# A change to a kernel

A Trainium2 kernel in Tile. Each change is traced through the code before it is run; then its result is given, and at the end why.

## The inputs

From the reference program:

~~~python
kernel_name = 'mk_flamingo_gated_d2_seqx_r8_9b3e4b'
~~~

The reference program's inputs, by name, type and shape:

~~~text
x: float32 [16, 128, 256]
ctx_2048: float32 [16, 128, 256]
mask_BxS2_if1: int32 [16, 128]
g_xattn: float32 [2]
g_ffn: float32 [2]
L0_xattn_ln_w: float32 [256]
L0_xattn_ln_b: float32 [256]
L0_xattn_wq: float32 [2048, 256]
L0_xattn_wq_scale: float32 []
L0_xattn_q_in_scale: float32 [256]
L0_xattn_wqx: float32 [2048, 256]
L0_xattn_wqx_scale: float32 []
L0_xattn_qx_in_scale: float32 [256]
L0_xattn_wk: float32 [1024, 256]
L0_xattn_wk_scale: float32 []
L0_xattn_k_in_scale: float32 [256]
L0_xattn_wv: float32 [1024, 256]
L0_xattn_wv_scale: float32 []
L0_xattn_v_in_scale: float32 [256]
L0_xattn_w_kv_x: float32 [2048, 256]
L0_xattn_qln_w: float32 [128]
L0_xattn_qln_b: float32 [128]
L0_xattn_kln_w: float32 [128]
L0_xattn_kln_b: float32 [128]
L0_xattn_qxln_w: float32 [128]
L0_xattn_qxln_b: float32 [128]
L0_xattn_kxln_w: float32 [128]
L0_xattn_kxln_b: float32 [128]
L0_xattn_wproj: float32 [256, 4096]
L0_xattn_proj_w_scale: float32 []
L0_xattn_proj_in_scale: float32 []
L0_xattn_proj_smooth: float32 [4096]
L0_ffn_gate_w: float32 [704, 256]
L0_ffn_up_w: float32 [704, 256]
L0_ffn_down_w: float32 [256, 704]
L0_ffn_gate_s: float32 [704]
L0_ffn_up_s: float32 [704]
L0_ffn_down_s: float32 [256]
L1_xattn_w_q: float32 [256, 256]
L1_xattn_w_k: float32 [64, 256]
L1_xattn_w_v: float32 [64, 256]
L1_xattn_w_o: float32 [256, 256]
L1_xattn_b_o: float32 [256]
L1_ffn_w_gate: float32 [256, 8]
L1_ffn_w1: float32 [8, 256, 1024]
L1_ffn_w2: float32 [8, 1024, 256]
~~~

## The kernel

This version passes the check below.

~~~python
import math
from contextlib import ExitStack
import concourse.bass as bass
import concourse.tile as tile
from concourse import mybir
from concourse.masks import make_identity
from concourse._compat import with_exitstack
F32 = mybir.dt.float32
F32R = mybir.dt.float32r
BF16 = mybir.dt.bfloat16
U16 = mybir.dt.uint16
I32 = mybir.dt.int32
AF = mybir.ActivationFunctionType
ALU = mybir.AluOpType
AX = mybir.AxisListType
P = 128
B = 16
DM = 256
KD = DM // P
EPS = 1e-5
FP8_MAX = 448.0
NEG = -1e30
C_LNW, C_LNB, C_IN, C_QLN, C_SM, C_GS, C_US, NVEC = 0, 2, 4, 12, 20, 52, 58, 64
S_WQ, S_WK, S_WV, S_WQX, S_WP, S_PIN, S_G, NSC = 0, 1, 2, 3, 4, 5, 6, 10
K_Q, K_K, K_V, K_QX = 0, 1, 2, 3
@with_exitstack
def flamingo_kernel(
    ctx: ExitStack,
    tc: tile.TileContext,
    x_in: bass.AP,
    ctxT: bass.AP,
    mask: bass.AP,
    vecs: bass.AP,
    scalars: bass.AP,
    wqT: bass.AP,
    wqxT: bass.AP,
    wkT: bass.AP,
    wvT: bass.AP,
    wkvxT: bass.AP,
    wprojT: bass.AP,
    gateT: bass.AP,
    upT: bass.AP,
    downT: bass.AP,
    down_s: bass.AP,
    aqT: bass.AP,
    akT: bass.AP,
    avT: bass.AP,
    aoT: bass.AP,
    b_o: bass.AP,
    w_gate: bass.AP,
    w1: bass.AP,
    w2: bass.AP,
    out: bass.AP,
):
    nc = tc.nc
    NI = upT.shape[1]
    NE = w_gate.shape[1]
    FF = w1.shape[2]
    CAP = B * P // NE
    NH, NG, HD = 32, 8, 8
    const = ctx.enter_context(tc.tile_pool(name="const", bufs=1))
    small = ctx.enter_context(tc.tile_pool(name="small", bufs=3))
    psum0 = ExitStack()
    psum = psum0.enter_context(tc.tile_pool(name="psum", bufs=2, space=bass.MemoryType.PSUM))
    dram = ctx.enter_context(tc.tile_pool(name="dram", bufs=1, space=bass.MemoryType.DRAM))
    def ps(tag, shape, bufs):
        return psum.tile(shape, F32, tag=tag, name=f"ps_{tag}", bufs=bufs)
    def ps_mm(shape):
        return ps("mm", shape, 2)
    def ps_tr(shape):
        return ps("tr", shape, 2)
    def ps_sc(shape):
        return ps("sc", shape, 2)
    def ps_pv(shape):
        return ps("pv", shape, 1)
    def ps_acc(shape):
        return ps("acc", shape, 1)
    def wait_for(ins, other, reason):
        tc.add_manual_dep(
            ins.ins, other.ins.name,
            mybir.DependencyInfo(mybir.DependencyClass.Sync, mybir.DependencyReason.DATA),
            reason=reason,
        )
    def kpn(ap):
        return ap.rearrange("(k p) n -> p k n", p=P)
    vec = const.tile([P, NVEC], F32, name="vec")
    sc = const.tile([P, NSC], F32, name="sc")
    nc.sync.dma_start(out=vec, in_=vecs)
    nc.sync.dma_start(out=sc, in_=scalars.partition_broadcast(P))
    ident = const.tile([P, P], F32, name="ident")
    make_identity(nc, ident)
    r_in = const.tile([P, 8], F32, name="r_in")
    nc.vector.reciprocal(r_in, vec[:, C_IN : C_IN + 8])
    r_sm = const.tile([P, 32], F32, name="r_sm")
    nc.vector.reciprocal(r_sm, vec[:, C_SM : C_SM + 32])
    tg = const.tile([P, 4], F32, name="tg")
    nc.scalar.activation(tg, sc[:, S_G : S_G + 4], AF.Tanh)
    projsc = const.tile([P, 1], F32, name="projsc")
    nc.vector.tensor_tensor(projsc, sc[:, S_WP : S_WP + 1], sc[:, S_PIN : S_PIN + 1], ALU.mult)
    nc.vector.tensor_tensor(projsc, projsc, tg[:, 0:1], ALU.mult)
    def layer_norm(pool, rows, y=None):
        n = len(rows)
        st = small.tile([P, n, 6], F32, tag="ln_st", name="ln_st")
        mv = small.tile([P, n, 2], F32, tag="ln_mv", name="ln_mv")
        if y is None:
            y = pool.tile([P, n, DM], F32, tag="ln_y", name="ln_y")
        for j, r in enumerate(rows):
            nc.vector.bn_stats(st[:, j, :], r)
            nc.vector.bn_aggr(mv[:, j, :], st[:, j, :])
        v = small.tile([P, n], F32, tag="ln_v", name="ln_v")
        nc.vector.tensor_scalar(v, mv[:, :, 1], EPS, None, ALU.add)
        rstd = rsqrt(small, v, n, "ln", 2)
        for j, r in enumerate(rows):
            nc.vector.tensor_scalar(
                y[:, j, :], r, mv[:, j, 0:1], rstd[:, j : j + 1], ALU.subtract, ALU.mult
            )
        return y
    def transposed(pool, y, n, tag):
        t = pool.tile([P, KD, n * P], F32, tag=tag, name=tag)
        for k in range(KD):
            pt = ps_tr([P, n, P])
            for j in range(n):
                nc.tensor.transpose(pt[:, j, :], y[:, j, k * P : (k + 1) * P], ident)
            nc.any.tensor_copy(t[:, k, :], pt.rearrange("p n t -> p (n t)"))
        return t
    SCALE0 = 1.0 / math.sqrt(P)
    NST = 512
    wsc = const.tile([P, 8], F32, name="wsc")
    for kind in range(4):
        nc.vector.tensor_scalar(
            wsc[:, 2 * kind : 2 * kind + 2], vec[:, C_IN + 2 * kind : C_IN + 2 * kind + 2],
            sc[:, kind : kind + 1], None, ALU.mult,
        )
    hv = const.tile([P, 8], F32, name="hv")
    nc.vector.tensor_copy(hv, vec[:, C_QLN : C_QLN + 8])
    for c in (0, 4):
        nc.vector.tensor_scalar(hv[:, c : c + 2], hv[:, c : c + 2], SCALE0, None, ALU.mult)
    def rsqrt(pool, v, n, tag, bufs):
        r = pool.tile([P, n], F32, tag=f"{tag}_r", name=f"{tag}_r", bufs=bufs)
        a = pool.tile([P, n], F32, tag=f"{tag}_a", name=f"{tag}_a", bufs=bufs)
        nc.scalar.activation(a, v, AF.Ln)
        nc.scalar.activation(r, a, AF.Exp, scale=-0.5)
        nc.vector.tensor_tensor(a, r, r, ALU.mult)
        nc.vector.tensor_tensor(a, a, v, ALU.mult)
        nc.vector.tensor_scalar(a, a, -0.5, 1.5, ALU.mult, ALU.add)
        nc.vector.tensor_tensor(r, r, a, ALU.mult)
        return r
    act_set = nc.scalar.preload_act_table_set("natural_log_exp_and_others")
    tc.keep_in_program_order(act_set)
    def split(st, scale, hi, lo):
        if scale is None:
            nc.scalar.copy(hi, st)
            nc.vector.tensor_tensor(lo, st, hi.bitcast(F32), ALU.subtract)
        else:
            nc.scalar.activation(hi, st, AF.Copy, scale=scale)
            nc.vector.scalar_tensor_tensor(
                lo, st, scale, hi.bitcast(F32), ALU.mult, ALU.subtract
            )
    def center(st, dst):
        nh = NST // P
        sh = st.rearrange("p (h d) -> p h d", d=P)
        mean = small.tile([P, nh], F32, tag="wmean", name="wmean")
        nc.vector.tensor_reduce(mean, sh, AX.X, ALU.add)
        nc.vector.tensor_scalar(mean, mean, 1.0 / P, None, ALU.mult)
        nc.gpsimd.tensor_tensor(
            dst.rearrange("p (h d) -> p h d", d=P), sh,
            mean[:, :, None].to_broadcast([P, nh, P]), ALU.subtract,
        )
    def e4m3(dsts, y, pool):
        n = y.shape[1]
        e = pool.tile([P, n], BF16, tag="e8_e", name="e8_e")
        t = pool.tile([P, n], BF16, tag="e8_t", name="e8_t")
        nc.vector.tensor_scalar(y, y, FP8_MAX, -FP8_MAX, ALU.min, ALU.max)
        nc.vector.tensor_scalar(
            e.bitcast(U16), y.bitcast(U16), 0x7F80, None, ALU.bitwise_and
        )
        nc.vector.tensor_scalar(e, e, 2.0**-6, 24.0, ALU.max, ALU.mult)
        nc.vector.tensor_tensor(t, y, e, ALU.add)
        def last():
            at = 0
            for dst in dsts:
                part = slice(at, at + dst.shape[1])
                nc.gpsimd.tensor_tensor(dst, t[:, part], e[:, part], ALU.subtract)
                at += dst.shape[1]
        return last
    xqx = dram.tile([B, P, KD * P], F32, name="xqx")
    x1 = dram.tile([B, P, DM], F32, name="x1")
    NU = 2 * B
    xp = ctx.enter_context(tc.tile_pool(name="xp", bufs=1, side="right"))
    x = []
    with (
        tc.tile_pool(name="w0", bufs=1, side="right") as wp,
        tc.tile_pool(name="a0", bufs=2, reuse_waits="tile") as ap,
    ):
        wt = {}
        wpr = {}
        def load_split(kind, src, c):
            for k in range(KD):
                st = ap.tile([P, NST], F32, tag="stage", name="stage", bufs=3)
                nc.sync.dma_start(
                    out=st, in_=src[k * P : (k + 1) * P, c * NST : (c + 1) * NST]
                )
                scale = wsc[:, 2 * kind + k : 2 * kind + k + 1]
                if kind != K_V:
                    center(st, st)
                slot = "q" if kind == K_QX else "qkv"[kind]
                hi, lo = (
                    (xp if i and slot != "q" else wp).tile(
                        [P, NST], F32R, tag=f"w{slot}{i}{k}{c}", name=f"w{slot}{i}{k}{c}"
                    )
                    for i in range(2)
                )
                split(st, scale, hi, lo)
                wt[kind, 0, k, c], wt[kind, 1, k, c] = hi, lo
        def load_kvx(c, kv):
            for k in range(KD):
                slot = "kv"[kv]
                t = wp.tile([P, NST], F32, tag=f"w{slot}0{k}{c}", name=f"wx{slot}{k}{c}")
                c0 = kv * 1024 + c * NST
                nc.sync.dma_start(out=t, in_=wkvxT[k * P : (k + 1) * P, c0 : c0 + NST])
                if kv == 0:
                    center(t, t)
                wt["kvx", kv, k, c] = t
        def load_proj(cross, q):
            n = NST // DM
            dst = wp.tile([P, 4, 2, DM], F32R, tag=f"wp{q}", name=f"wp{q}")
            for c in range(0, 4, n):
                h0 = 16 * cross + 4 * q + c
                st = ap.tile([P, n, DM], F32, tag="stage", name="stage", bufs=3)
                nc.sync.dma_start(out=st, in_=kpn(wprojT)[:, h0 : h0 + n, :])
                split(st, None, dst[:, c : c + n, 0, :], dst[:, c : c + n, 1, :])
            wpr[cross, q] = dst
        norms = {}
        def stats(g):
            xg = ap.tile([P, 4, DM], F32, tag="xg", name="xg", bufs=1)
            nc.sync.dma_start(
                out=xg, in_=x_in[4 * g : 4 * g + 4].rearrange("b s d -> s b d")
            )
            mv = small.tile([P, 4, 2], F32, tag="mv0", name="mv0", bufs=2)
            for j in range(4):
                stx = small.tile([P, 6], F32, tag="st0", name="st0")
                nc.vector.bn_stats(stx, xg[:, j, :])
                nc.vector.bn_aggr(mv[:, j, :], stx)
            v1 = small.tile([P, 4], F32, tag="v1", name="v1", bufs=1)
            nc.vector.tensor_scalar(v1, mv[:, :, 1], EPS, None, ALU.add)
            r1 = rsqrt(small, v1, 4, "x1", 1)
            v2 = small.tile([P, 4], F32, tag="v2", name="v2", bufs=1)
            nc.vector.tensor_tensor(v2, r1, r1, ALU.mult)
            nc.vector.tensor_tensor(v2, v2, mv[:, :, 1], ALU.mult)
            nc.vector.tensor_scalar(v2, v2, EPS, None, ALU.add)
            r2 = rsqrt(small, v2, 4, "x2", 1)
            rr = small.tile([P, 4], F32, tag="rr", name="rr", bufs=2)
            nc.vector.tensor_tensor(rr, r1, r2, ALU.mult)
            for j in range(4):
                norms[4 * g + j] = (xg[:, j, :], mv[:, j, 0:1], rr[:, j : j + 1])
        class Unit:
            def __init__(self, u):
                self.b = u % B
                self.cross = u // B
                self.raws = {}
                self.qT = {}
                self.sc = {}
                self.e = {}
                self.eT = {}
                self.pv = {}
                self.cat = {}
                self.pm = {}
            def load(self):
                b = self.b
                if self.cross:
                    cx = ap.tile([P, KD, P], F32, tag="ctx", name="ctx")
                    nc.sync.dma_start(out=cx, in_=kpn(ctxT)[:, :, b * P : (b + 1) * P])
                    xx = ap.tile([P, KD * P], F32R, tag="xx", name="xx")
                    nc.sync.dma_start(out=xx.bitcast(F32), in_=xqx[b])
                    self.kv_lhs = [cx[:, k, :] for k in range(KD)]
                    self.q_lhs = [xx[:, k * P : (k + 1) * P] for k in range(KD)]
            def prep_norm(self):
                if self.cross:
                    return
                xb, mean, rr = norms[self.b]
                xh = ap.tile([P, DM], F32, tag="xh", name="xh")
                nc.vector.tensor_scalar(xh, xb, mean, rr, ALU.subtract, ALU.mult)
                self.xh = xh
            def prep_tr(self):
                if self.cross:
                    return
                lnT = ap.tile([P, KD, P], F32, tag="lnT", name="lnT")
                pt = ps_tr([P, KD, P])
                for k in range(KD):
                    nc.tensor.transpose(pt[:, k, :], self.xh[:, k * P : (k + 1) * P], ident)
                for k in range(KD):
                    nc.vector.tensor_scalar(
                        lnT[:, k, :], pt[:, k, :], vec[:, C_LNW + k : C_LNW + k + 1],
                        vec[:, C_LNB + k : C_LNB + k + 1], ALU.mult, ALU.add,
                    )
                self.lnT = lnT
            def prep_scale(self):
                if self.cross:
                    return
                y = ap.tile([P, 8, P], BF16, tag="in_y", name="in_y", bufs=1)
                nc.gpsimd.tensor_tensor(
                    y.rearrange("p (i k) t -> p i k t", k=KD),
                    self.lnT[:, None, :, :].to_broadcast([P, 4, KD, P]),
                    r_in.rearrange("p (i k) -> p i k", k=KD)[:, :, :, None].to_broadcast(
                        [P, 4, KD, P]
                    ),
                    ALU.mult,
                )
                self.y = y
            def prep_round(self):
                if self.cross:
                    return
                xs = ap.tile([P, 6 * P], F32R, tag="xs", name="xs")
                xx = ap.tile([P, KD * P], F32R, tag="xx", name="xx")
                self.last = e4m3([xs, xx], self.y.rearrange("p i t -> p (i t)"), ap)
                self.xs, self.xx = xs, xx
            def prep_last(self):
                if self.cross:
                    return
                self.last()
                nc.sync.dma_start(out=xqx[self.b], in_=self.xx.bitcast(F32))
                lhs = [
                    [self.xs[:, (2 * kind + k) * P : (2 * kind + k + 1) * P] for k in range(KD)]
                    for kind in range(3)
                ]
                self.q_lhs, self.k_lhs, self.v_lhs = lhs[K_Q], lhs[K_K], lhs[K_V]
            def project(self, blk):
                if self.cross and not 2 <= blk <= 5:
                    kv, c = divmod(blk, 6)
                    ops = [(self.kv_lhs[k], wt["kvx", kv, k, c]) for k in range(KD)]
                else:
                    if 2 <= blk <= 5:
                        kind, c, lhs = (K_QX if self.cross else K_Q), blk - 2, self.q_lhs
                    elif blk < 2:
                        kind, c, lhs = K_K, blk, self.k_lhs
                    else:
                        kind, c, lhs = K_V, blk - 6, self.v_lhs
                    ops = [(lhs[k], wt[kind, i, k, c]) for i in range(2) for k in range(KD)]
                pm = ps_mm([P, 512])
                for i, (l, r) in enumerate(ops):
                    nc.tensor.matmul(pm, l, r, start=(i == 0), stop=(i == len(ops) - 1))
                self.pm[blk] = pm
            def evict(self, blk):
                pm = self.pm.pop(blk)
                if blk >= 6:
                    if blk == 6:
                        self.vt = ap.tile([P, 1024], F32, tag="vt", name="vt")
                    c = blk - 6
                    nc.scalar.copy(self.vt[:, c * 512 : (c + 1) * 512], pm)
                    return
                raw = ap.tile([P, 4, P], F32, tag="raw", name="raw", bufs=9)
                nc.scalar.copy(raw.rearrange("p h d -> p (h d)"), pm)
                self.raws[blk] = raw
            def bn(self, blk):
                if blk >= 6:
                    return
                if blk == 0:
                    self.st = small.tile([P, 24, 6], F32, tag="q_st", name="q_st", bufs=2)
                for j in range(4):
                    nc.vector.bn_stats(self.st[:, 4 * blk + j, :], self.raws[blk][:, j, :])
            def rstd(self):
                st = self.st
                var = small.tile([P, 24], F32, tag="q_var", name="q_var", bufs=1)
                dif = small.tile([P, 24], F32, tag="q_dif", name="q_dif", bufs=1)
                nc.vector.tensor_tensor(dif, st[:, :, 1], st[:, :, 4], ALU.subtract)
                nc.vector.scalar_tensor_tensor(dif, dif, 0.25, dif, ALU.mult, ALU.mult)
                nc.vector.scalar_tensor_tensor(
                    var, st[:, :, 2], P * EPS, st[:, :, 5], ALU.add, ALU.add
                )
                nc.vector.scalar_tensor_tensor(var, var, 1.0 / P, dif, ALU.mult, ALU.add)
                self.r = rsqrt(small, var, 24, "q", 2)
            def mult_q(self, c):
                self.mult(c + 2)
            def heads_q(self, c):
                self.heads(c + 2)
            def mult(self, blk):
                src = self.raws[blk]
                nc.gpsimd.tensor_tensor(
                    src, src, self.r[:, 4 * blk : 4 * blk + 4, None].to_broadcast([P, 4, P]),
                    ALU.mult,
                )
            def heads(self, blk):
                src = self.raws.pop(blk)
                pt = ps_tr([P, 4, P])
                for j in range(4):
                    nc.tensor.transpose(pt[:, j, :], src[:, j, :], ident)
                if blk < 2:
                    if blk == 0:
                        self.kT = ap.tile([P, 8, P], F32, tag="kT", name="kT")
                    dst = self.kT[:, 4 * blk : 4 * blk + 4, :]
                else:
                    dst = ap.tile([P, 4, P], F32, tag="qT", name="qT")
                    self.qT[blk - 2] = dst
                col = (4 if self.cross else 0) + (2 if blk < 2 else 0)
                nc.scalar.activation(
                    dst, pt, AF.Identity, scale=hv[:, col : col + 1], bias=hv[:, col + 1 : col + 2]
                )
            def scores(self, c):
                qT = self.qT.pop(c)
                pscore = ps_sc([P, 4, P])
                for j in range(4):
                    nc.tensor.matmul(
                        pscore[:, j, :], qT[:, j, :], self.kT[:, 2 * c + j // 2, :],
                        start=True, stop=True,
                    )
                self.sc[c] = pscore
            def top(self, c):
                mx = small.tile([P, 4], F32, tag="mx", name="mx")
                nc.vector.tensor_reduce(mx, self.sc[c], AX.X, ALU.max, negate=True)
                self.mx = mx
            def exp(self, c):
                pscore = self.sc.pop(c)
                sums = small.tile([P, 4], F32, tag="sums", name="sums")
                e = ap.tile([P, 4, P], F32, tag="e", name="e", bufs=3)
                for j in range(4):
                    nc.scalar.activation(
                        e[:, j, :], pscore[:, j, :], AF.Exp, bias=self.mx[:, j : j + 1],
                        accum_out=sums[:, j : j + 1],
                    )
                self.e[c] = (e, sums)
            def recip(self, c):
                sums = self.e[c][1]
                nc.vector.reciprocal(sums, sums)
            def divide(self, c):
                e, sums = self.e[c]
                nc.gpsimd.tensor_tensor(
                    e, e, sums[:, :, None].to_broadcast([P, 4, P]), ALU.mult
                )
            def probs(self, c):
                e, _ = self.e.pop(c)
                pt = ps_tr([P, 4, P])
                for j in range(4):
                    nc.tensor.transpose(pt[:, j, :], e[:, j, :], ident)
                eT = ap.tile([P, 4, P], F32, tag="eT", name="eT")
                nc.scalar.copy(eT, pt)
                self.eT[c] = eT
            def values(self, c):
                eT = self.eT.pop(c)
                pv = ps_pv([P, 4, P])
                for g in range(2):
                    gg = 2 * c + g
                    nc.tensor.matmul(
                        pv[:, 2 * g : 2 * g + 2, :], self.vt[:, gg * P : (gg + 1) * P],
                        eT[:, 2 * g : 2 * g + 2, :], start=True, stop=True,
                    )
                self.pv[c] = pv
            def smooth(self, c):
                pv = self.pv.pop(c)
                if c % 2 == 0:
                    self.cy = ap.tile([P, 8, P], BF16, tag="cat_y", name="cat_y")
                h0 = 16 * self.cross + 4 * c
                nc.vector.tensor_tensor(
                    self.cy[:, 4 * (c % 2) : 4 * (c % 2) + 4, :], pv,
                    r_sm[:, h0 : h0 + 4, None].to_broadcast([P, 4, P]), ALU.mult,
                )
            def quant(self, c):
                if c % 2 == 0:
                    return
                cat = ap.tile([P, 8, P], F32R, tag="cat", name="cat")
                self.clast = e4m3(
                    [cat.rearrange("p h s -> p (h s)")],
                    self.cy.rearrange("p h s -> p (h s)"), ap,
                )
                self.cat[c // 2] = cat
            def quant_last(self, c):
                if c % 2 == 1:
                    self.clast()
            def output(self, c):
                if c == 0:
                    self.acc = ps_acc([P, 2 * DM])
                    self.xb = ap.tile([P, DM], F32, tag="xb", name="xb")
                    src = x1[self.b] if self.cross else x_in[self.b]
                    nc.sync.dma_start(out=self.xb, in_=src)
                for j in range(4):
                    h = 4 * c + j
                    nc.tensor.matmul(
                        self.acc, self.cat[c // 2][:, h % 8, :], wpr[self.cross, c][:, j, :, :],
                        start=(h == 0), stop=(h == 15),
                    )
            def residual(self):
                xb = to = self.xb
                if self.cross:
                    if self.b % 2 == 0:
                        slot = f"w{'kv'[self.b // 8]}1{self.b // 4 % 2}{self.b // 2 % 2}"
                        pair = xp.tile([P, 2, DM], F32, tag=slot, name="x")
                        x.extend([pair[:, 0, :], pair[:, 1, :]])
                    to = x[self.b]
                for i in range(2):
                    nc.vector.scalar_tensor_tensor(
                        to, self.acc[:, i * DM : (i + 1) * DM], projsc, xb if i == 0 else to,
                        ALU.mult, ALU.add,
                    )
                if not self.cross:
                    nc.sync.dma_start(out=x1[self.b], in_=xb)
        units = [Unit(u) for u in range(NU)]
        loads = {}
        def at(n, f, *args):
            loads.setdefault(n, []).append((f, args))
        for c in range(2):
            at(-8, load_split, K_K, wkT, c)
            at(-6, load_split, K_Q, wqT, c)
            at(-5, load_split, K_Q, wqT, c + 2)
            at(-4, load_split, K_V, wvT, c)
            at(4 * B - 8 + c, load_kvx, c, 0)
            at(4 * B - 7 + c, load_split, K_QX, wqxT, c)
            at(4 * B - 6 + c, load_split, K_QX, wqxT, c + 2)
            at(4 * B - 4 + c, load_kvx, c, 1)
        for q in range(4):
            at(-2 + q // 2, load_proj, 0, q)
            at(4 * B + 2 + q, load_proj, 1, q)
        def do(n, lag, name, *args):
            m = n - lag
            if 0 <= m < 4 * NU:
                getattr(units[m // 4], name)(m % 4, *args)
        def once(n, step, name, *args):
            m = n - step
            if m % 4 == 0 and 0 <= m // 4 < NU:
                getattr(units[m // 4], name)(*args)
        def front(n, i):
            m = n + 5
            u, step = m // 4, m % 4
            return (units[u], 2 * step + i) if 0 <= u < NU else None
        first, last = -11, 4 * NU + 7
        for n in range(first, last + 1):
            for m in range(0, B, 4):
                if n == 4 * m - 11:
                    stats(m // 4)
            once(n, -8, "load")
            for f, args in loads.get(n, ()):
                f(*args)
            ab = [front(n, i) for i in range(2)]
            do(n, 1, "recip")
            do(n, 4, "quant_last")
            do(n, 1, "divide")
            do(n, 0, "scores")
            do(n, 2, "probs")
            do(n, 0, "top")
            do(n, 0, "exp")
            if ab[0]:
                ab[0][0].project(ab[0][1])
                ab[0][0].evict(ab[0][1])
            once(n, -6, "prep_last")
            do(n, 3, "values")
            do(n, 3, "smooth")
            if ab[0]:
                ab[0][0].bn(ab[0][1])
            once(n, -2, "rstd")
            for blk in range(2):
                once(n, -2, "mult", blk)
                once(n, -1, "heads", blk)
            do(n, -2, "mult_q")
            do(n, -1, "heads_q")
            do(n, 3, "quant")
            if ab[1]:
                ab[1][0].project(ab[1][1])
                ab[1][0].evict(ab[1][1])
                ab[1][0].bn(ab[1][1])
            do(n, 5, "output")
            once(n, 8, "residual")
            once(n, -8, "prep_norm")
            once(n, -8, "prep_tr")
            once(n, -7, "prep_scale")
            once(n, -7, "prep_round")
    G = 4
    NT = G * P
    NIC = (NI + P - 1) // P
    tp = ExitStack()
    wp = tp.enter_context(tc.tile_pool(name="w1", bufs=1, reuse_waits="tile"))
    fp = tp.enter_context(tc.tile_pool(name="f0", bufs=2, reuse_waits="tile"))
    NF = NI // P
    TAIL = NI - NF * P
    assert 2 * TAIL == P and NIC == NF + 1
    wgu = wp.tile([P, KD, 2 * NI], F32, name="wgu")
    us_tail = wp.tile([P, 1], F32, name="us_tail")
    wd = wp.tile([P, NIC, DM], F32, name="wd")
    dsb = wp.tile([P, DM], F32, name="dsb")
    nc.sync.dma_start(out=wgu[:, :, :NI], in_=kpn(gateT))
    nc.sync.dma_start(out=wgu[:, :, NI : NI + TAIL], in_=kpn(upT)[:, :, NF * P :])
    nc.sync.dma_start(out=wgu[:, :, NI + TAIL :], in_=kpn(upT)[:, :, : NF * P])
    nc.scalar.dma_start(out=wd[:, :NF, :], in_=kpn(downT[: NF * P, :]))
    nc.scalar.dma_start(out=wd[TAIL:, NF, :], in_=downT[NF * P :, :])
    nc.scalar.dma_start(out=us_tail[TAIL:, :], in_=vecs[:TAIL, C_US + NF : C_US + NIC])
    nc.scalar.dma_start(out=dsb, in_=down_s.partition_broadcast(P))
    nc.vector.tensor_scalar(dsb, dsb, tg[:, 2:3], None, ALU.mult)
    def gate_up(g):
        y = layer_norm(fp, [x[b] for b in range(g * G, (g + 1) * G)])
        hT = transposed(fp, y, G, "hT")
        hd = fp.tile([P, NIC, NT], F32, tag="hd", name="hd")
        for i in range(NIC):
            pg = ps_mm([P, NT])
            pu = ps_sc([P, NT]) if i < NF else pg
            for dst, c0 in ((pg, i * P), (pu, NI + TAIL + i * P))[: 2 if i < NF else 1]:
                for k in range(KD):
                    nc.tensor.matmul(
                        dst, wgu[:, k, c0 : c0 + P], hT[:, k, :],
                        start=(k == 0), stop=(k == KD - 1),
                    )
            gate = slice(0, P if i < NF else TAIL)
            up = slice(0 if i < NF else TAIL, P)
            us = vec[:, C_US + i : C_US + i + 1] if i < NF else us_tail
            sg = fp.tile([P, NT], F32, tag="sg", name="sg")
            nc.scalar.activation(
                sg[up, :], pg[gate, :], AF.Silu, scale=vec[gate, C_GS + i : C_GS + i + 1]
            )
            nc.vector.scalar_tensor_tensor(
                hd[up, i, :], pu[up, :], us[up, :], sg[up, :], ALU.mult, ALU.mult
            )
        return hd
    def down(b, hd, po):
        j = b % G
        for i in range(NIC):
            up = slice(0 if i < NF else TAIL, P)
            nc.tensor.matmul(
                po, hd[up, i, j * P : (j + 1) * P], wd[up, i, :],
                start=(i == 0), stop=(i == NIC - 1),
            )
        t = fp.tile([P, DM], F32, tag="fo", name="fo")
        nc.vector.tensor_tensor(t, po, dsb, ALU.mult)
        nc.vector.tensor_tensor(x[b], x[b], t, ALU.add)
    cp = ctx.enter_context(
        tc.tile_pool(name="w2", bufs=1, side="right", reuse_waits="tile")
    )
    rp = ctx.enter_context(
        tc.tile_pool(name="r1", bufs=2, side="right", reuse_waits="tile")
    )
    SCALE1 = 1.0 / math.sqrt(HD)
    NQ = NH // NG
    RW = 2 * DM + 2
    NONE = 2 * B * P
    disp = dram.tile([2 * B * P, RW], F32, name="disp")
    out_rows = out.rearrange("b s d -> (b s) d")
    empty = cp.tile([P, RW], F32, name="empty")
    nc.gpsimd.memset(empty, 0.0)
    nc.gpsimd.memset(empty[:, RW - 1 : RW].bitcast(I32), NONE)
    for j in range(B):
        nc.sync.dma_start(out=disp[j * P : (j + 1) * P, :], in_=empty)
    number = cp.tile([P, B], I32, name="number")
    nc.gpsimd.iota(number, pattern=[[P, B]], base=0, channel_multiplier=1)
    wgt = cp.tile([P, KD, NE], F32, name="wgt")
    nc.sync.dma_start(out=wgt, in_=kpn(w_gate))
    ones = cp.tile([P, P], F32, name="ones")
    nc.gpsimd.memset(ones, 1.0)
    before = cp.tile([P, P], F32, name="before")
    nc.gpsimd.affine_select(
        out=before, in_=ones, pattern=[[1, P]], compare_op=ALU.is_gt, fill=0.0,
        base=0, channel_multiplier=-1,
    )
    rank = cp.tile([P, NE], F32, name="rank")
    nc.gpsimd.iota(
        rank, pattern=[[-1, NE]], base=NE, channel_multiplier=0,
        allow_small_or_imprecise_dtypes=True,
    )
    spare = cp.tile([P, B], F32, name="spare")
    nc.gpsimd.iota(
        spare, pattern=[[P, B]], base=B * P, channel_multiplier=1,
        allow_small_or_imprecise_dtypes=True,
    )
    cum = cp.tile([P, NE], F32, name="cum")
    nc.vector.memset(cum, 0.0)
    slot_s = cp.tile([P, B], I32, name="slot_s")
    ROUTES = ((0, 4), (4, 4), (8, 4), (12, 3), (15, 1))
    toks = {}
    scatters, plain = [], []
    def route(b0, G):
        bs = range(b0, b0 + G)
        gsl = slice(b0, b0 + G)
        row = toks.pop(b0)
        y = row[:, :, 0:DM]
        layer_norm(rp, [row[:, j, DM : 2 * DM] for j in range(G)], y)
        yield
        hT = transposed(rp, y, G, "rT")
        yield
        lg = ps("mm", [P, G, NE], 1)
        for j in range(G):
            for k in range(KD):
                nc.tensor.matmul(
                    lg[:, j, :], hT[:, k, j * P : (j + 1) * P], wgt[:, k, :],
                    start=(k == 0), stop=(k == KD - 1),
                )
        yield
        lt = small.tile([P, G, NE], F32, tag="lt", name="lt")
        mx = small.tile([P, G], F32, tag="gmx", name="gmx")
        oh = small.tile([P, G, NE], F32, tag="oh", name="oh")
        ex = small.tile([P, G, NE], F32, tag="ex", name="ex")
        s1 = small.tile([P, G], F32, tag="s1", name="s1")
        shape = [P, G, NE]
        nc.vector.tensor_reduce(mx, lg, AX.X, ALU.max)
        nc.vector.tensor_tensor(lt, lg, mx[:, :, None].to_broadcast(shape), ALU.subtract)
        nc.scalar.activation(ex, lt, AF.Exp)
        nc.vector.tensor_reduce(s1, ex, AX.X, ALU.add)
        nc.vector.reciprocal(s1, s1)
        nc.vector.tensor_scalar(oh, lt, 0.0, None, ALU.is_equal)
        nc.vector.tensor_tensor(oh, oh, rank[:, None, :].to_broadcast(shape), ALU.mult)
        nc.vector.tensor_reduce(mx, oh, AX.X, ALU.max)
        nc.vector.tensor_tensor(oh, oh, mx[:, :, None].to_broadcast(shape), ALU.is_equal)
        prev = small.tile([P, G, NE], F32, tag="prev", name="prev")
        for j in range(G):
            nc.vector.tensor_copy(prev[:, j, :], cum)
            nc.vector.tensor_tensor(cum, cum, oh[:, j, :], ALU.add)
        yield
        pl = ps("mm", [P, G, NE], 1)
        nc.tensor.matmul(pl, before, oh, start=True, stop=False)
        nc.tensor.matmul(pl, ones, prev, start=False, stop=True)
        yield
        loc = small.tile([P, G], F32, tag="loc", name="loc")
        keep = small.tile([P, G], F32, tag="keep", name="keep")
        slot = small.tile([P, G], F32, tag="slot", name="slot")
        nc.vector.tensor_tensor(ex, pl, oh, ALU.mult)
        nc.vector.tensor_reduce(loc, ex, AX.X, ALU.add)
        nc.vector.tensor_scalar(keep, loc, float(CAP), None, ALU.is_lt)
        nc.vector.tensor_scalar(slot, mx, -float(CAP), float(NE * CAP), ALU.mult, ALU.add)
        nc.vector.tensor_tensor(slot, slot, loc, ALU.add)
        nc.vector.tensor_scalar(row[:, :, 2 * DM], s1, tg[:, 3:4], None, ALU.mult)
        nc.vector.tensor_copy(row[:, :, 2 * DM + 1].bitcast(I32), number[:, gsl])
        nc.vector.tensor_tensor(slot, slot, spare[:, gsl], ALU.subtract)
        nc.vector.tensor_tensor(slot, slot, keep, ALU.mult)
        nc.vector.tensor_tensor(slot_s[:, gsl], slot, spare[:, gsl], ALU.add)
        for j, b in enumerate(bs):
            ins = nc.gpsimd.indirect_dma_start(
                out=disp[:],
                out_offset=bass.IndirectOffsetOnAxis(ap=slot_s[:, b : b + 1], axis=0),
                in_=row[:, j, :],
                in_offset=None,
            )
            for other in scatters:
                tc.declare_no_dep(ins.ins, other.ins, reason="rows of different tokens")
            scatters.append(ins)
            plain.append(nc.sync.dma_start(out=out[b], in_=row[:, j, DM : 2 * DM]))
    f1 = ExitStack()
    cq = f1.enter_context(tc.tile_pool(name="a1c", bufs=1, side="right", reuse_waits="tile"))
    gp = f1.enter_context(tc.tile_pool(name="a1f", bufs=2, side="right", reuse_waits="tile"))
    aq = cq.tile([P, KD, DM], F32, name="aq")
    ak = cq.tile([P, KD, DM], F32, name="ak")
    av = cq.tile([P, KD, NG * HD], F32, name="av")
    ao = cq.tile([P, KD, DM], F32, name="ao")
    bo = cq.tile([P, DM], F32, name="bo")
    nc.sync.dma_start(out=aq, in_=kpn(aqT))
    nc.sync.dma_start(out=ak, in_=kpn(akT))
    nc.sync.dma_start(out=av, in_=kpn(avT))
    nc.sync.dma_start(out=ao, in_=kpn(aoT))
    nc.sync.dma_start(out=bo, in_=b_o.partition_broadcast(P))
    identb = cq.tile([P, P], BF16, name="identb")
    nc.vector.tensor_copy(identb, ident)
    causal = cq.tile([P, P], F32, name="causal")
    nc.gpsimd.memset(causal, 0.0)
    nc.gpsimd.affine_select(
        out=causal, in_=causal, pattern=[[-1, P]], compare_op=ALU.is_ge, fill=NEG,
        base=0, channel_multiplier=1,
    )
    hmask = cq.tile([P, NQ], F32, name="hmask")
    nc.vector.memset(hmask, 0.0)
    for q in range(P // 32):
        rows = hmask[32 * q : 32 * q + 32, :]
        nc.gpsimd.memset(rows, 1.0)
        nc.gpsimd.affine_select(
            out=rows, in_=rows, pattern=[[-HD, NQ]], compare_op=ALU.is_ge, fill=0.0,
            base=0, channel_multiplier=1,
        )
        nc.gpsimd.affine_select(
            out=rows, in_=rows, pattern=[[HD, NQ]], compare_op=ALU.is_ge, fill=0.0,
            base=HD - 1, channel_multiplier=-1,
        )
    ones8 = cq.tile([P, NQ, 32], F32, name="ones8")
    vpads = [cq.tile([P, NG, NQ, 32], F32, name=f"vpad{i}") for i in range(2)]
    nc.gpsimd.memset(ones8, 0.0)
    for i in range(NQ):
        nc.gpsimd.memset(ones8[:, i, HD * i : HD * i + HD], 1.0)
    for t in vpads:
        nc.gpsimd.memset(t, 0.0)
    front = {}
    def load(g):
        cT = gp.tile([P, KD, NT], F32, tag="cT", name="cT")
        nc.gpsimd.dma_start(out=cT, in_=kpn(ctxT)[:, :, g * NT : (g + 1) * NT])
        mi = gp.tile([P, NT], I32, tag="mi", name="mi", bufs=1)
        nc.sync.dma_start(
            out=mi, in_=mask[g * NT : (g + 1) * NT].partition_broadcast(P)
        )
        comb = gp.tile([P, G, P], BF16, tag="comb", name="comb")
        pad = gp.tile([P, NT], F32, tag="pad", name="pad", bufs=1)
        nc.vector.tensor_scalar(pad, mi, 0.0, NEG, ALU.is_equal, ALU.mult)
        nc.vector.tensor_tensor(
            comb, pad.rearrange("p (b t) -> p b t", b=G),
            causal[:, None, :].to_broadcast([P, G, P]), ALU.min,
        )
        front[g] = {"cT": cT, "comb": comb}
    def norm(g):
        rows = [x[b] for b in range(g * G, (g + 1) * G)]
        st = small.tile([P, G, 6], F32, tag="ln_st", name="ln_st")
        mv = small.tile([P, G, 2], F32, tag="ln_mv", name="ln_mv")
        v = small.tile([P, G], F32, tag="ln_v", name="ln_v")
        y = gp.tile([P, G, DM], F32, tag="ln_y", name="ln_y", bufs=1)
        for j, r in enumerate(rows):
            nc.vector.bn_stats(st[:, j, :], r)
            nc.vector.bn_aggr(mv[:, j, :], st[:, j, :])
        nc.vector.tensor_scalar(v, mv[:, :, 1], EPS, None, ALU.add)
        rstd = rsqrt(small, v, G, "l1", 2)
        for j, r in enumerate(rows):
            nc.gpsimd.tensor_scalar(
                y[:, j, :], r, mv[:, j, 0:1], rstd[:, j : j + 1], ALU.subtract, ALU.mult
            )
        front[g]["y"] = y
    def turn(g):
        y = front[g]["y"]
        hT = gp.tile([P, KD, NT], F32, tag="hT", name="hT", bufs=1)
        for k in range(KD):
            pt = psum.tile([P, G, P], F32, tag="tr", name="ps_tr", bufs=2)
            for j in range(G):
                nc.tensor.transpose(pt[:, j, :], y[:, j, k * P : (k + 1) * P], ident)
            nc.scalar.copy(hT[:, k, :], pt.rearrange("p n t -> p (n t)"))
        front[g]["hT"] = hT
    def qk(g, i, c):
        f = front[g]
        if c == 0:
            f[i] = gp.tile([P, KD, NT], F32, tag="qk"[i], name="qk"[i] + "T")
        w, src = ((aq, f["hT"]), (ak, f["cT"]))[i]
        pm = psum.tile([P, NT], F32, tag="mm", name="ps_mm")
        for k in range(KD):
            nc.tensor.matmul(
                pm, w[:, k, c * P : (c + 1) * P], src[:, k, :],
                start=(k == 0), stop=(k == KD - 1),
            )
        if i == 0:
            nc.scalar.activation(f[i][:, c, :], pm, AF.Copy, scale=SCALE1)
        else:
            nc.scalar.copy(f[i][:, c, :], pm)
    kbs, vps, es, eTs, oTs, scs, mxs = {}, {}, {}, {}, {}, {}, {}
    def keys(b):
        g, j = divmod(b, G)
        f = front[g]
        tok = slice(j * P, (j + 1) * P)
        kb = ap.tile([P, KD, NQ, P], F32, tag="kb", name="kb")
        for c in range(KD):
            nc.gpsimd.tensor_tensor(
                kb[:, c], f[1][:, c, None, tok].to_broadcast([P, NQ, P]),
                hmask[:, :, None].to_broadcast([P, NQ, P]), ALU.mult,
            )
        pm = psum.tile([P, NG, HD], F32, tag="mm", name="ps_mm")
        for k in range(KD):
            nc.tensor.matmul(
                pm, f["cT"][:, k, tok], av[:, k, :], start=(k == 0), stop=(k == KD - 1)
            )
        vp = vpads[b % 2]
        for i in range(NQ):
            nc.vector.tensor_copy(vp[:, :, i, HD * i : HD * i + HD], pm)
        kbs[b], vps[b] = kb, vp
    def scores(n):
        b, c, p = n // 4, n // 2 % 2, n % 2
        g, j = divmod(b, G)
        f = front[g]
        tok = slice(j * P, (j + 1) * P)
        s = psum.tile([P, 2, NQ, P], F32, tag="sc", name="ps_sc", bufs=2)
        for i in range(2):
            nc.tensor.matmul(
                s[:, i], identb, f["comb"][:, j, None, :].to_broadcast([P, NQ, P]),
                start=True, stop=False,
            )
        with tc.high_priority(offset=100):
            for i in range(2):
                rows = slice(32 * (2 * p + i), 32 * (2 * p + i) + 32)
                nc.tensor.matmul(
                    s[:, i], f[0][rows, c, tok], kbs[b][rows, c], start=False, stop=True
                )
        scs[n] = s
    def top(n):
        mx = small.tile([P, 8], F32, tag="mx8", name="mx8")
        nc.vector.tensor_reduce(
            mx, scs[n].rearrange("p i h t -> p (i h) t"), AX.X, ALU.max, negate=True
        )
        mxs[n] = mx
    def exp(n):
        s, mx = scs.pop(n), mxs.pop(n)
        e = ap.tile([P, 8, P], F32, tag="e", name="e", bufs=3)
        for i in range(8):
            nc.scalar.activation(
                e[:, i, :], s[:, i // NQ, i % NQ, :], AF.Exp, bias=mx[:, i : i + 1]
            )
        es[n] = e
    def probs(n):
        e = es.pop(n)
        eT = ap.tile([P, 2, NQ, P], F32, tag="eT", name="eT", bufs=3)
        for i in range(2):
            pt = psum.tile([P, NQ, P], F32, tag="tr", name="ps_tr", bufs=2)
            for h in range(NQ):
                nc.tensor.transpose(pt[:, h, :], e[:, NQ * i + h, :], ident)
            nc.vector.tensor_copy(eT[:, i], pt)
        eTs[n] = eT
    def values(n):
        if n % 2 == 0:
            return
        b, c = n // 4, n // 2 % 2
        if c == 0:
            oTs[b] = ap.tile([P, KD, P], F32, tag="oT", name="oT")
        o = psum.tile([P, 2, P], F32, tag="pv", name="ps_pv", bufs=1)
        for t in range(2):
            for h in range(NQ):
                for q in range(4):
                    lhs = ones8[:, h, :] if t else vps[b][:, 4 * c + q, h, :]
                    nc.tensor.matmul(
                        o[32 * q : 32 * q + 32, t, :], lhs,
                        eTs[n - 1 + q // 2][:, q % 2, h, :],
                        start=(h == 0), stop=(h == NQ - 1),
                    )
        r = ap.tile([P, P], F32, tag="rsum", name="rsum")
        nc.vector.reciprocal(r, o[:, 1, :])
        nc.vector.tensor_tensor(oTs[b][:, c, :], o[:, 0, :], r, ALU.mult)
    def output(b):
        oT = oTs.pop(b)
        pw = psum.tile([P, DM], F32, tag="mm", name="ps_mm")
        for k in range(KD):
            nc.tensor.matmul(pw, oT[:, k, :], ao[:, k, :], start=(k == 0), stop=(k == KD - 1))
        t = ap.tile([P, DM], F32, tag="t", name="t")
        nc.vector.tensor_tensor(t, pw, bo, ALU.add)
        b0, count = next(r for r in ROUTES if r[0] <= b < r[0] + r[1])
        if b == b0:
            toks[b] = rp.tile([P, count, RW], F32, tag="row", name="row")
        nc.vector.scalar_tensor_tensor(
            toks[b0][:, b - b0, DM : 2 * DM], t, tg[:, 1:2], x[b], ALU.mult, ALU.add
        )
    def front_step(g, i):
        if i == 0:
            load(g)
            norm(g)
        elif i == 3:
            turn(g)
        elif 5 <= i < 9:
            qk(g, (i - 5) // 2, (i - 5) % 2)
    hds = {}
    for g in range(B // G):
        hd = gate_up(g)
        if g == B // G - 1:
            break
        for b in range(g * G, (g + 1) * G):
            down(b, hd, ps_pv([P, DM]) if b % 2 else ps_acc([P, DM]))
            if g == 1:
                for i in range(3 * (b % G), 3 * (b % G) + 3):
                    front_step(0, i)
    psum0.close()
    act_set = nc.scalar.preload_act_table_set("natural_log_exp_and_others")
    tc.keep_in_program_order(act_set)
    f2 = ExitStack()
    ap = f2.enter_context(tc.tile_pool(name="a1", bufs=2, side="right", reuse_waits="tile"))
    psum = f2.enter_context(
        tc.tile_pool(
            name="psum1", bufs=1, space=bass.MemoryType.PSUM, reuse_waits="tile"
        )
    )
    N1 = 4 * B
    routes = []
    for n in range(-2, N1 + 5):
        if 0 <= n < N1:
            scores(n)
            top(n)
        if 0 <= n - 1 < N1:
            probs(n - 1)
        if 0 <= n < N1:
            exp(n)
        if 0 <= n < G:
            down(B - G + n, hd, psum.tile([P, DM], F32, tag="mm", name="ps_mm"))
            if n == G - 1:
                tp.close()
                ep = ctx.enter_context(tc.tile_pool(name="e1", bufs=2, reuse_waits="tile"))
        if 0 <= n - 2 < N1:
            values(n - 2)
        m = n + 2
        if m % 4 == 0 and 0 <= m < N1:
            keys(m // 4)
        g, i = divmod(n + 12, 16)
        if 1 <= g < B // G:
            front_step(g, i)
        for stages in routes:
            next(stages, None)
        m = n - 4
        if m % 4 == 3 and 0 <= m < N1:
            output(m // 4)
            for b0, count in ROUTES:
                if m // 4 == b0 + count - 1:
                    routes.append(route(b0, count))
    for stages in routes:
        for _ in stages:
            pass
    f2.close()
    f1.close()
    psum = ctx.enter_context(
        tc.tile_pool(
            name="psum2", bufs=2, space=bass.MemoryType.PSUM, reuse_waits="tile"
        )
    )
    NFC = FF // P
    NCC = CAP // P
    for e in range(NE):
        w1t = ep.tile([P, KD, FF], F32, tag="w1t", name="w1t")
        w2t = ep.tile([P, NFC, DM], F32, tag="w2t", name="w2t")
        nc.scalar.dma_start(out=w1t, in_=kpn(w1[e]))
        nc.scalar.dma_start(out=w2t, in_=kpn(w2[e]))
        xe = ep.tile([P, NCC, RW], F32, tag="xe", name="xe")
        ins = nc.sync.dma_start(
            out=xe, in_=disp[e * CAP : (e + 1) * CAP, :].rearrange("(c p) d -> p c d", p=P)
        )
        for other in scatters:
            wait_for(ins, other, "every token may be here")
        xT = transposed(ep, xe[:, :, 0:DM], NCC, "xT")
        hT = ep.tile([P, NFC, CAP], F32, tag="heT", name="heT")
        for f in range(NFC):
            ph = ps_mm([P, CAP])
            for k in range(KD):
                nc.tensor.matmul(
                    ph, w1t[:, k, f * P : (f + 1) * P], xT[:, k, :],
                    start=(k == 0), stop=(k == KD - 1),
                )
            nc.scalar.activation(hT[:, f, :], ph, AF.Gelu_apprx_tanh)
        oe = ep.tile([P, NCC, DM], F32, tag="oe", name="oe")
        for c in range(NCC):
            po = ps_sc([P, DM])
            for f in range(NFC):
                nc.tensor.matmul(
                    po, hT[:, f, c * P : (c + 1) * P], w2t[:, f, :],
                    start=(f == 0), stop=(f == NFC - 1),
                )
            nc.vector.scalar_tensor_tensor(
                oe[:, c, :], po, xe[:, c, 2 * DM : 2 * DM + 1], xe[:, c, DM : 2 * DM],
                ALU.mult, ALU.add,
            )
            ins = nc.gpsimd.indirect_dma_start(
                out=out_rows,
                out_offset=bass.IndirectOffsetOnAxis(
                    ap=xe[:, c, 2 * DM + 1 : 2 * DM + 2].bitcast(I32), axis=0
                ),
                in_=oe[:, c, :],
                in_offset=None,
                bounds_check=B * P - 1,
                oob_is_err=False,
            )
            for other in plain:
                wait_for(ins, other, "the plain row comes first")
def _laid_out(i):
    import numpy as np
    def t(a):
        return np.ascontiguousarray(np.asarray(a).T)
    def cols(name, n=None):
        a = np.asarray(i[name]).reshape(-1)
        n = -(-a.size // P) if n is None else n
        return np.concatenate([a, np.zeros(n * P - a.size, a.dtype)]).reshape(n, P)
    a0, f0, a1, f1 = "L0_xattn_", "L0_ffn_", "L1_xattn_", "L1_ffn_"
    vec_names = [
        "ln_w", "ln_b", "q_in_scale", "k_in_scale", "v_in_scale", "qx_in_scale",
        "qln_w", "qln_b", "kln_w", "kln_b", "qxln_w", "qxln_b", "kxln_w", "kxln_b", "proj_smooth",
    ]
    vecs = [cols(a0 + n) for n in vec_names] + [cols(f0 + "gate_s"), cols(f0 + "up_s")]
    sc_names = [a0 + n for n in (
        "wq_scale", "wk_scale", "wv_scale", "wqx_scale", "proj_w_scale", "proj_in_scale"
    )] + ["g_xattn", "g_ffn"]
    ctx = np.asarray(i["ctx_2048"])
    wk1 = np.asarray(i[a1 + "w_k"])
    return [
        ("x", np.ascontiguousarray(i["x"])),
        ("ctxT", t(ctx.reshape(-1, ctx.shape[-1]))),
        ("mask", np.ascontiguousarray(i["mask_BxS2_if1"]).reshape(-1)),
        ("vecs", t(np.concatenate(vecs))),
        ("scalars", np.concatenate([np.asarray(i[n]).reshape(-1) for n in sc_names])),
        ("wqT", t(i[a0 + "wq"])),
        ("wqxT", t(i[a0 + "wqx"])),
        ("wkT", t(i[a0 + "wk"])),
        ("wvT", t(i[a0 + "wv"])),
        ("wkvxT", t(i[a0 + "w_kv_x"])),
        ("wprojT", t(i[a0 + "wproj"])),
        ("gateT", t(i[f0 + "gate_w"])),
        ("upT", t(i[f0 + "up_w"])),
        ("downT", t(i[f0 + "down_w"])),
        ("down_s", np.ascontiguousarray(i[f0 + "down_s"])),
        ("aqT", t(i[a1 + "w_q"])),
        ("akT", t(np.repeat(wk1.reshape(8, 1, 8, -1), 4, axis=1).reshape(256, -1))),
        ("avT", t(i[a1 + "w_v"])),
        ("aoT", t(i[a1 + "w_o"])),
        ("b_o", np.ascontiguousarray(i[a1 + "b_o"])),
        ("w_gate", np.ascontiguousarray(i[f1 + "w_gate"])),
        ("w1", np.ascontiguousarray(i[f1 + "w1"])),
        ("w2", np.ascontiguousarray(i[f1 + "w2"])),
    ]
def kernel(**inputs):
    import concourse.bacc as _bacc
    from concourse.bass_utils import run_bass_kernel_spmd as _run
    nc = _bacc.Bacc("TRN2", target_bir_lowering=False, num_devices=1)
    arrays, args = {}, []
    for name, a in _laid_out(inputs):
        arrays[f"in_{name}"] = a
        args.append(
            nc.dram_tensor(
                f"in_{name}", a.shape, mybir.dt.from_np(a.dtype), kind="ExternalInput"
            ).ap()
        )
    args.append(nc.dram_tensor("out_x", (B, P, DM), F32, kind="ExternalOutput").ap())
    with tile.TileContext(nc) as tc:
        flamingo_kernel(tc, *args)
    r = _run(nc, [arrays], core_ids=[0])
    return r.results[0]["out_x"]
~~~

## The check

Each version is built for the chip and then run in the instruction-level simulator with its race detector on. The run must end, and the outputs must be finite and agree with the reference within bounds. A version can fail by a data race, a semaphore race, a deadlock, NaN or inf, wrong values, a read of memory that it has not written, or a refusal by the build. The simulator fills memory that was never written with NaN and refuses most reads of bytes that still belong to an earlier tile. Tile gives a tile its slot at its first write; tiles of one tag take their slots in the order in which the code first writes them, while other ready work may be reordered; a deadlock over slots is found when the kernel is built. The race detector takes semaphore waits and drains, with what follows from them, as order. Queue order serves between TensorE's matmuls and transposes, except in the row-tile case below; on another engine it does not order a compute instruction's write after an earlier compute instruction's read, whatever the distance. It also counts as data races, when nothing orders them, two engines on one PSUM bank and 32-partition quadrant, reads included; two matmuls from different row tiles of one tiling mode into one bank and quadrant; and two Pool instructions in which different Q7 cores both read or both write the same 16 partitions, the cores being counted from each operand's start partition. A wait on an engine's compute instruction covers its earlier compute instructions. Most reads of SBUF or PSUM bytes last written under another tensor's name are refused, padding included.

## Change 1, to the kernel above

~~~diff
--- before.py
+++ after.py
@@ -264,6 +264,7 @@
                 self.eT = {}
                 self.pv = {}
                 self.cat = {}
+                self.cy = {}
                 self.pm = {}
             def load(self):
                 b = self.b
@@ -348,7 +349,7 @@
                     c = blk - 6
                     nc.scalar.copy(self.vt[:, c * 512 : (c + 1) * 512], pm)
                     return
-                raw = ap.tile([P, 4, P], F32, tag="raw", name="raw", bufs=9)
+                raw = ap.tile([P, 4, P], F32, tag="raw", name="raw", bufs=10)
                 nc.scalar.copy(raw.rearrange("p h d -> p (h d)"), pm)
                 self.raws[blk] = raw
             def bn(self, blk):
@@ -447,19 +448,20 @@
             def smooth(self, c):
                 pv = self.pv.pop(c)
                 if c % 2 == 0:
-                    self.cy = ap.tile([P, 8, P], BF16, tag="cat_y", name="cat_y")
+                    self.cy[c // 2] = ap.tile([P, 8, P], BF16, tag="cat_y", name="cat_y")
                 h0 = 16 * self.cross + 4 * c
                 nc.vector.tensor_tensor(
-                    self.cy[:, 4 * (c % 2) : 4 * (c % 2) + 4, :], pv,
+                    self.cy[c // 2][:, 4 * (c % 2) : 4 * (c % 2) + 4, :], pv,
                     r_sm[:, h0 : h0 + 4, None].to_broadcast([P, 4, P]), ALU.mult,
                 )
             def quant(self, c):
                 if c % 2 == 0:
                     return
+                cy = self.cy.pop(c // 2)
                 cat = ap.tile([P, 8, P], F32R, tag="cat", name="cat")
                 self.clast = e4m3(
                     [cat.rearrange("p h s -> p (h s)")],
-                    self.cy.rearrange("p h s -> p (h s)"), ap,
+                    cy.rearrange("p h s -> p (h s)"), ap,
                 )
                 self.cat[c // 2] = cat
             def quant_last(self, c):
@@ -520,17 +522,18 @@
             m = n + 5
             u, step = m // 4, m % 4
             return (units[u], 2 * step + i) if 0 <= u < NU else None
-        first, last = -11, 4 * NU + 7
+        first, last = -12, 4 * NU + 8
         for n in range(first, last + 1):
             for m in range(0, B, 4):
-                if n == 4 * m - 11:
+                if n == 4 * m - 12:
                     stats(m // 4)
             once(n, -8, "load")
             for f, args in loads.get(n, ()):
                 f(*args)
             ab = [front(n, i) for i in range(2)]
+            once(n, -2, "rstd")
             do(n, 1, "recip")
-            do(n, 4, "quant_last")
+            do(n, 5, "quant_last")
             do(n, 1, "divide")
             do(n, 0, "scores")
             do(n, 2, "probs")
@@ -539,28 +542,27 @@
             if ab[0]:
                 ab[0][0].project(ab[0][1])
                 ab[0][0].evict(ab[0][1])
-            once(n, -6, "prep_last")
+            once(n, -7, "prep_last")
             do(n, 3, "values")
             do(n, 3, "smooth")
             if ab[0]:
                 ab[0][0].bn(ab[0][1])
-            once(n, -2, "rstd")
             for blk in range(2):
-                once(n, -2, "mult", blk)
-                once(n, -1, "heads", blk)
+                once(n, blk - 2, "mult", blk)
+                once(n, blk - 1, "heads", blk)
             do(n, -2, "mult_q")
             do(n, -1, "heads_q")
-            do(n, 3, "quant")
+            do(n, 4, "quant")
             if ab[1]:
                 ab[1][0].project(ab[1][1])
                 ab[1][0].evict(ab[1][1])
                 ab[1][0].bn(ab[1][1])
-            do(n, 5, "output")
-            once(n, 8, "residual")
-            once(n, -8, "prep_norm")
-            once(n, -8, "prep_tr")
-            once(n, -7, "prep_scale")
-            once(n, -7, "prep_round")
+            do(n, 6, "output")
+            once(n, 9, "residual")
+            once(n, -8, "prep_round")
+            once(n, -9, "prep_scale")
+            once(n, -10, "prep_norm")
+            once(n, -10, "prep_tr")
     G = 4
     NT = G * P
     NIC = (NI + P - 1) // P
~~~

### Trace

1. The hunks in order.
 - `self.cy = {}`: a per-unit dict.
 - Tag `raw` goes from 9 to 10 slots of 2048 B.
 - `smooth` keys `cat_y` (2 slots) by `c // 2`; `quant` pops it.
 - The loop bounds become -12 and 4*NU+8 = 136; `stats` runs at 4m-12.
 - `rstd` moves ahead of `recip` in the same trip; `quant_last` lag 4 becomes 5.
 - `prep_last` goes to 4u-7; block 1 of `mult`/`heads` comes one trip later; `quant` lag 3 becomes 4.
 - `output` lag becomes 6 and `residual` 9; prep goes to norm/tr 4u-10, scale 4u-9, round 4u-8.

2. Space. Two KiB are added, so the phase 0 total is formed. xp has 8 tags of 2048 = 16384. w0 has wk0/wv0 16384, wq 32768, wp 32768 = 81920. a0: stage 6144, xg 4096, ctx/xx/xh/lnT 8192, in_y 2048, xs 6144, e8_e and e8_t 8192, vt 8192, raw 20480, kT 8192, qT 4096, e 6144, eT 4096, cat_y 4096, cat 8192, xb 2048; sum 100352. const is about 1120. small is about 5300, with NE 8. Total is about 205,000 B against about 208 KiB, the usable size the Trainium skill (SBUF) gives. Some 7.7 KiB remain.

3. Prep chain for u=0: stats at -12, norm and transpose at -10, scale at -9, round at -8, last at -7, first projection at -5 (`m = n + 5`). Every producer runs in an earlier trip than its consumer, so placing `prep_round` above `prep_scale` in the text does no harm: for one unit they run in different trips. norm precedes tr in the same trip, also in the text.
 Does `xg` (bufs=1) get overwritten early? stats(1) runs at n=4; unit 3 reads group 0 in `prep_norm` at n=2. For the last group, stats(3) is at n=36 and unit 11 reads at 34. `in_y` (bufs=1): unit u writes at 4u-9; unit u-1's readers, all in `e4m3` before `last`, are at 4u-12.

4. `xs` has two slots. Unit u+2 first writes at 4u+1 and unit u's V projection is at 4u-2. `xx` of unit 15 is written at 53, and cross unit 16 loads its own at 56; unit 14's slot was sent to `xqx` at 49. DRAM row b is written at 4b-7 and read at 4(b+16)-8. These close.

5. `e8_e`/`e8_t`, two slots shared by prep and quant. Trips modulo 4: round at 0 and `prep_last` at 1; quant c=1 at 1, after `prep_last` in the text, its last at 2; quant c=3 at 3, its last at 0, before `prep_round`. One pair is alive at a time. `clast` is set at 4u+5, called at 4u+6, set again at 4u+7 and called at 4u+8; no closure is replaced before its call.

6. `cat_y`. smooth c=0 writes at 4u+3, c=1 at 4u+4, quant c=1 reads at 4u+5. smooth c=2 at 4u+5 precedes that quant in the text; an attribute would have been replaced, but `self.cy[c // 2]` keeps both, in two slots. Next unit's c=0 at 4u+7 reuses the first slot, whose last reader was at 4u+5. The pop has a matching key, 0 then 1.

7. `cat`, `acc`. `quant_last` c=1 at 4u+6 precedes output c=0 in that trip, and output c=1 follows at 4u+7. The second `cat` is written at 4u+8 ahead of output c=2. Output c=3 at 4u+9 comes before `residual` at 4u+9; the next unit opens `acc` at 4u+10. For u=31 the residual is at n=133, inside the bound 136.

8. `rstd` at 4u-2 runs before that trip's bn. Is `st` complete? Blocks 4 and 5 run at step 2, n=4u-3, so all 24 heads are there. `self.r` is needed by mult 0 at 4u-2, mult 1 at 4u-1, and mult_q until 4u+1; the next write is at 4u+2, in another slot.
 heads 1 is now at n=4u, after scores c=0 of the same trip. Does scores read unwritten kT? c=0 takes indices 0 and 1, written by heads 0 at 4u-1. Block 1 writes 4..7, first read by c=2 at 4u+2. Nothing unwritten is read.

9. `raw` with 10 slots. Evictions: 0,1 at 4u-5; 2,3 at 4u-4; 4,5 at 4u-3; next unit 4u-1, 4u, 4u+1. The eleventh tile (block 4 of the next unit, at 4u+1) takes block 0's slot, freed by heads at 4u-1. The twelfth takes block 2's, freed at 4u-1. No tile waits on a later reader.

10. Weight loads did not move while output did. `at(4 * B + 2 + q, load_proj, 1, q)` is n = 66+q. Unit 15's `output` with c=q is now n = 60+q+6 = 66+q, and loads come first in the trip. `wp{q}` has one slot in w0. So the write of the cross weights is traced before the last read of the self weights. Wrong values? `wpr[cross, q]` is keyed by cross, so the matmul still names the old tile. Tile's release of a tile depends on all its accessors, and the new tile gets the slot at its first write; that write must wait for the four matmuls.

11. Does that wait close a cycle? The blocked work is `split`'s scalar copy and DVE subtract, with their stage tiles. output(15, 0) needs `cat[0]`, from quant_last at 66, and `acc`, freed by residual of unit 14 at 65. None of these reads `wpr[1, *]` or a `stage` tile, and `stage` has no later user than these four loads. For q=1 the matmuls at 67 need the same `cat`; for q=2,3 the second one, from quant_last at 68. load_proj(1,1) fills the third stage slot and waits for a fourth, freed once wp0 is written; again nothing in output(15, *) waits on it. First use of `wpr[1,0]` is unit 16 at n=70. No cycle exists in data or in tag order. It remains that the blocked copy has higher program priority than work it waits for; since other ready work may be scheduled past it, it is delayed only.

12. The x slots: `residual` of unit 16 writes `wk100` at n=73; the K lo weight was last read by unit 15 at 55. QX, kvx loads and front trips are unchanged: QX c=0 at 57 follows unit 15's blk 2 at 56. x1 row b is written at 4b+9 and read at 4b+70.

13. Weighing: every moved producer still precedes its consumer, the arithmetic is unchanged, and space fits. The riskiest new access is unit 15's output reading `wp{q}` after the next generation's write is traced; it closes by the release depending on all accessors and by the absence of any path from `wpr[1, q]` back to unit 15. If the builder could not pass over the blocked copy, a build-time slot deadlock would be the failure. The forecast is a pass.

Verdict before the run: it passes the check (chance of passing: 70 in 100).

### Result

The version passed the check. It also gave the right result on a Trainium2 chip.

## Why change 1 passed

A near version read memory that it had not written, or went out of bounds:

~~~text
RuntimeError: Attempt to read data for sbuf tensor cat_y_894 (id: 202) accessed memory that's partially uninitialized
~~~

From that version to this one:

~~~diff
--- before.py
+++ after.py
@@ -265,4 +265,5 @@
                 self.pv = {}
                 self.cat = {}
+                self.cy = {}
                 self.pm = {}
             def load(self):
@@ -448,8 +449,8 @@
                 pv = self.pv.pop(c)
                 if c % 2 == 0:
-                    self.cy = ap.tile([P, 8, P], BF16, tag="cat_y", name="cat_y")
+                    self.cy[c // 2] = ap.tile([P, 8, P], BF16, tag="cat_y", name="cat_y")
                 h0 = 16 * self.cross + 4 * c
                 nc.vector.tensor_tensor(
-                    self.cy[:, 4 * (c % 2) : 4 * (c % 2) + 4, :], pv,
+                    self.cy[c // 2][:, 4 * (c % 2) : 4 * (c % 2) + 4, :], pv,
                     r_sm[:, h0 : h0 + 4, None].to_broadcast([P, 4, P]), ALU.mult,
                 )
@@ -457,8 +458,9 @@
                 if c % 2 == 0:
                     return
+                cy = self.cy.pop(c // 2)
                 cat = ap.tile([P, 8, P], F32R, tag="cat", name="cat")
                 self.clast = e4m3(
                     [cat.rearrange("p h s -> p (h s)")],
-                    self.cy.rearrange("p h s -> p (h s)"), ap,
+                    cy.rearrange("p h s -> p (h s)"), ap,
                 )
                 self.cat[c // 2] = cat
~~~

The easiest break was the `cat_y` tile. `quant` now runs at lag 4 while `smooth` stays at lag 3, so in trip 4u+5 `do(n, 3, "smooth")` handles c=2 before `do(n, 4, "quant")` handles c=1. At c=2, `smooth` makes a new tile and has filled only heads 0 to 3 of its 8; heads 4 to 7 come at 4u+6.

With `self.cy` as one attribute, that trip replaces the reference, and `quant` for c=1 passes the half-written second tile to `e4m3`, whose first instruction clamps the whole tile. That is the near version's message: `cat_y_894` "accessed memory that's partially uninitialized". The lines that differ between the versions are exactly this attribute.

`self.cy[c // 2] = ap.tile(...)` together with `cy = self.cy.pop(c // 2)` keeps both halves reachable: key 0 is read at 4u+5, key 1 at 4u+7. The two slots of the tag suffice, because the next unit's first write is at 4u+7 and key 0's last read is at 4u+5.

The old kernel needed no dict: at lag 3, `quant` c=1 ran at 4u+4, one trip before the replacement. The deciding rule comes from the code's trip order; the check refuses the unwritten read.

The trace in hindsight. Step 6 decided it: it saw that "an attribute would have been replaced" at 4u+5 and closed that with the dict, which is the near version's fault. 

Step 13 named another place as riskiest, unit 15's `output` against the `wp{q}` reload. The counts hold (both at 66+q), and the pass settles its doubt: the build found no slot deadlock. Step 11 rested there on the scheduler passing over a blocked copy. Step 2's total rested on a rounded `small` sum; the build shows that the space fits.

To carry over. When a consumer in a software-pipelined loop is moved a trip later, check whether its producer has by then rebound the Python attribute through which the tile is found; slots alone do not protect a replaced reference.
